# A change to a kernel

A Trainium2 kernel in raw Bass. Each change is traced through the code before it is run; then its result is given, and at the end why.

## The inputs

From the reference program:

~~~python
kernel_name = 'mk_macaron_d1_jaxref_r8_33ad34'
_drawn_inputs = setup_inputs
def setup_inputs(seed: int=0):
    np.random.seed(seed)
    _w = jnp.asarray
    def _L0_attn_setup():
        import jax, jax.numpy as jnp
        import numpy as np
        D_MODEL = 256
        NUM_HEADS = 16
        HEAD_DIM = D_MODEL // NUM_HEADS
        SCALE = HEAD_DIM ** (-0.5)
        ALPHA = 1.0
        key = jax.random.key(seed)
        ks = jax.random.split(key, 9)
        B, T = (2, 256)
        s = 0.02
        w = lambda k: jax.random.normal(k, (D_MODEL, D_MODEL), jnp.float32) * s
        b = lambda k: jax.random.normal(k, (D_MODEL,), jnp.float32) * s
        return {'x': jax.random.normal(ks[0], (B, T, D_MODEL), jnp.float32), 'q_w': w(ks[1]), 'q_b': b(ks[2]), 'k_w': w(ks[3]), 'k_b': b(ks[4]), 'v_w': w(ks[5]), 'v_b': b(ks[6]), 'o_w': w(ks[7]), 'o_b': b(ks[8])}
    _L0_attn_in = _L0_attn_setup()
    def _L0_ffn_setup():
        import jax, jax.numpy as jnp
        import numpy as np
        TOPK = 2
        NORM_TOPK = True
        SCALE = 1.0
        EPS = 1e-09
        key = jax.random.key(seed)
        ks = jax.random.split(key, 9)
        h, i, E = (256, 128, 16)
        std = 0.02
        return {'x': jax.random.normal(ks[0], (1, 256, h), jnp.float32), 'Wr': jax.random.normal(ks[1], (E, h), jnp.float32) * std, 'bias': jnp.zeros((E,), jnp.float32), 'Wg': jax.random.normal(ks[2], (E, h, i), jnp.float32) * std, 'Wu': jax.random.normal(ks[3], (E, h, i), jnp.float32) * std, 'Wd': jax.random.normal(ks[4], (E, i, h), jnp.float32) * std, 'sWg': jax.random.normal(ks[5], (h, i), jnp.float32) * std, 'sWu': jax.random.normal(ks[6], (h, i), jnp.float32) * std, 'sWd': jax.random.normal(ks[7], (i, h), jnp.float32) * std}
    _L0_ffn_in = _L0_ffn_setup()
    _d = {'L0_attn_x': _L0_attn_in['x'], 'L0_attn_q_w': _L0_attn_in['q_w'], 'L0_attn_q_b': _L0_attn_in['q_b'], 'L0_attn_k_w': _L0_attn_in['k_w'], 'L0_attn_k_b': _L0_attn_in['k_b'], 'L0_attn_v_w': _L0_attn_in['v_w'], 'L0_attn_v_b': _L0_attn_in['v_b'], 'L0_attn_o_w': _L0_attn_in['o_w'], 'L0_attn_o_b': _L0_attn_in['o_b'], 'L0_ffn_Wr': _L0_ffn_in['Wr'], 'L0_ffn_bias': _L0_ffn_in['bias'], 'L0_ffn_Wg': _L0_ffn_in['Wg'], 'L0_ffn_Wu': _L0_ffn_in['Wu'], 'L0_ffn_Wd': _L0_ffn_in['Wd'], 'L0_ffn_sWg': _L0_ffn_in['sWg'], 'L0_ffn_sWu': _L0_ffn_in['sWu'], 'L0_ffn_sWd': _L0_ffn_in['sWd']}
    _x0 = _d['L0_attn_x']
    _d['L0_attn_x'] = jax.random.normal(jax.random.fold_in(jax.random.key(seed), 1), (2, 512, 256), dtype=_x0.dtype)
    del _x0
    return _d
def setup_inputs(seed=0):
    import zlib
    import numpy as np
    out = dict(_drawn_inputs(seed))
    spreads = {'L0_ffn_bias': (0.0, 0.8)}
    factors = {'L0_attn_q_w': 8.0,
     'L0_attn_q_b': 64.0,
     'L0_attn_k_w': 8.0,
     'L0_attn_k_b': 22.548,
     'L0_attn_v_b': 8.0,
     'L0_attn_o_b': 2.954,
     'L0_ffn_Wr': 7.39,
     'L0_ffn_Wg': 6.784,
     'L0_ffn_Wu': 6.694,
     'L0_ffn_Wd': 6.69,
     'L0_ffn_sWg': 4.845,
     'L0_ffn_sWu': 4.753,
     'L0_ffn_sWd': 4.769}
    for name, (base, spread) in spreads.items():
        noise = np.random.default_rng([zlib.crc32(name.encode()), seed]).standard_normal(out[name].shape)
        drawn = base * np.exp(spread * noise) if base else spread * noise
        out[name] = jnp.asarray(drawn.astype(out[name].dtype))
    for name, factor in factors.items():
        out[name] = (out[name] * factor).astype(out[name].dtype)
    return out
~~~

## The kernel

This version passes the check below. Parts that the changes do not touch are left out, as marked.

~~~python
from contextlib import ExitStack
import concourse.bass as bass
from concourse import mybir
ALU = mybir.AluOpType
ACT = mybir.ActivationFunctionType
AX = mybir.AxisListType
F32 = mybir.dt.float32
F32R = mybir.dt.float32r
BF16 = mybir.dt.bfloat16
I32 = mybir.dt.int32
U32 = mybir.dt.uint32
P = 128
NEG = -3.0e38
def macaron_kernel(nc, x, q_w, k_w, v_w, o_w, qk_b, v_b, o_b, r_w, r_b, experts, masks, out):
    B, SEQ, D = x.shape
    E = experts.shape[0] - 1
    F = experts.shape[2] // 6
    N = B * SEQ
# ... lines 19 to 21 left out
    H, HD = 16, 16
    QT = SEQ // P
    NB = (2 * N + E * (P - 1)) // P
    G = 4
    NG = B * H // G
    RING = 4
    PEEL = 5
    EPS_LN, EPS_TOP = 1e-5, 1e-9
    WE = KT * 2 * F + D
    GU = 2 * F
# ... lines 32 to 39 stand in the diff
    out_v = out.rearrange("b (t p) d -> p (b t) d", p=P)
    slots_x = nc.dram_tensor("slots_x", (NB * P, XW), F32, kind="Internal").ap()
    results = nc.dram_tensor("results", (2 * 2 * N, D), F32, kind="Internal").ap()
    parts_d = nc.dram_tensor("parts_d", (2, KT, B, 3, P, SEQ), BF16, kind="Internal").ap()
    with ExitStack() as ctx:
        def sb(name, shape, dt=F32, to=ctx):
            return to.enter_context(nc.sbuf_tensor(name, shape, dt))
        def sem(name):
            return ctx.enter_context(nc.semaphore(name))
        bank = [ctx.enter_context(nc.psum_tensor(f"bank{i}", [P, 512], F32)) for i in range(8)]
        wh = sb("wh", [P, E + 1, WE], F32R)
        r0 = ExitStack()
        w_raw = sb("w_raw", [P, E + 1, WE], F32, r0)
        r0.close()
# ... lines 54 to 61 left out
        ident_b = sb("ident_b", [P, P], BF16)
        ones_b = sb("ones_b", [P, P], BF16)
        below_b = sb("below_b", [P, P], BF16)
        stats = sb("stats", [P, NT, 6])
        mv = sb("mv", [P, NT, 2])
        rstd = sb("rstd", [P, NT])
# ... lines 68 to 76 stand in the diff
        vb = sb("vb", [P, D])
        ob = sb("ob", [P, D])
        rb = sb("rb", [P, E])
        dn = sb("dn", [P, E])
        kk = sb("kk", [P, NT])
# ... lines 82 to 89 left out
        base = sb("base", [P, E])
# ... lines 91 to 99 left out
        r0 = ExitStack()
        wa_raw = [sb(f"wa_raw{j}", [P, KT, D], F32, r0) for j in "qkv"]
        r0.close()
        wa_l = [sb(f"wa{j}_l", [P, KT, D], F32R, r1) for j in "qkv"]
        wa = [[sb(f"wa{j}_h", [P, KT, D], F32R, r1), wa_l[j]] for j in range(3)]
        r1.close()
# ... lines 106 to 112 stand in the diff
        yg += [sb(f"yg{i}", [P, 2, D], F32, r0) for i in range(4, NT)]
        r0.close()
        xb = [sb(f"xb{i}", [P, XW], F32, r2) for i in range(RING)]
        yi = [sb(f"yi{i}", [P, 1], U32, r2) for i in range(2 * RING)]
        xT = [[sb(f"xT{j}_{i}", [P, KT, P], F32R, r2) for i in "hl"] for j in range(2)]
# ... lines 118 to 132 left out
        sb("below_xo", [P, 4 * G * SEQ], BF16, r3)
        xo = [sb(f"xo_{i}", [P, KT, SEQ], F32R, r3) for i in "hl"]
        r3.close()
        stk_k, stk_q = [], []
        for i in range(3):
            stk_k.append(sb(f"stk_k{i}", [STD, G, SEQ], BF16))
# ... lines 139 to 145 stand in the diff
        pq = [sb(f"pq{i}", [P, 512], F32, r3) for i in range(2)]
        part = [sb(f"part{j}", [P, 3, SEQ], BF16, r3) for j in range(3)]
        for t in (0, NT // 2):
            part.append(xn[:, t:t + 4, :].rearrange("p t d -> p (t d)")[:, 0:3 * SEQ // 2].bitcast(BF16)
                        .rearrange("p (i t) -> p i t", i=3))
# ... lines 151 to 154 left out
        r0 = ExitStack()
        wo_raw = sb("wo_raw", [P, KT, D], F32, r0)
        r0.close()
        wo = [wo_h, sb("wo_l", [P, KT, D], F32R, r3)]
        r3.close()
        r4.close()
        sb("below_v", [P, 3584], F32)
        V = sb("V", [P, NT, H * VW + 16])
# ... lines 163 to 208 left out
        s_cm0 = sem("s_cm0")
        s_cmb = sem("s_cmb")
        s_was = [sem(f"s_was{i}") for i in range(3)]
        s_wah = sem("s_wah")
        s_wap = sem("s_wap")
# ... lines 214 to 220 stand in the diff
        s_qk = sem("s_qk")
        s_ph = sem("s_ph")
        s_pr = sem("s_pr")
        s_pm = sem("s_pm")
        s_pl = sem("s_pl")
# ... lines 226 to 229 left out
        s_s = sem("s_s")
        s_max = sem("s_max")
# ... lines 232 to 236 left out
        s_exp = sem("s_exp")
# ... lines 238 to 247 left out
        EARLY = 8
        POOL_LOWS = range(2, EARLY)
        VEC_LOWS = [q for q in range(E + 1) if q not in POOL_LOWS]
        NJ = NT + NB
        behind = {0: (3, 0), 2: (3, 384), 1: (4, 0)}
# ... lines 253 to 258 stand in the diff
        def three(eng, to, xs, ws, ins):
            terms = [(k, a, b) for k in range(KT) for a, b in ((0, 0), (0, 1), (1, 0))] if ins is None else ins
            for i, (k, a, b) in enumerate(terms):
                mm = eng.matmul(to, xs(k, a), ws(k, b), start=i == 0, stop=i == len(terms) - 1)
            return mm
# ... lines 264 to 269 left out
        def turned(n, r, i):
            to, at = (xo, 2 * P * r) if n == 2 and r < 2 else (xnT, 2 * P * r)
            return to[i][:, :, at:at + 2 * P]
# ... lines 273 to 279 left out
        def _(sp):
            def load_x(r):
                sp.dma_start(res[:, 2 * r:2 * r + 2, :], x_v[:, 2 * r:2 * r + 2, :]).then_inc(s_x[r], 16)
            def load_expert(q):
                sp.dma_start(w_raw[:, order[q], :], experts[order[q]]).then_inc(s_w[q], 16)
            for r in range(NP_):
                load_x(r)
            sp.dma_start(rw_s[:], r_w).then_inc(s_small, 16)
            sp.dma_start(rb[:], r_b.partition_broadcast(P)).then_inc(s_small, 16)
# ... lines 289 to 298 stand in the diff
            sp.dma_start(slots_x.rearrange("(p a) d -> p a d", p=P),
                         zeros[:, None, :].to_broadcast([P, NB, XW])).then_inc(s_fill, 16)
            for q in range(EARLY, EARLY + 3):
                load_expert(q)
            for q, (gate_sem, count) in zip(range(EARLY + 3, E + 1, 2), ((s_to, 2), (s_sc[0], 8 * NT), (s_to, 3))):
                sp.wait_ge(gate_sem, count)
                load_expert(q)
                load_expert(q + 1)
            def blocks(f):
                def load(q, r):
                    sp.dma_start(xb[r][:], slots_x[bass.ds((q * RING + r) * P, P), :]).then_inc(s_xb[r], 16)
                def step(q, r):
                    sp.wait_ge(s_xt, q * RING + (r + f * NB + 1))
                    sp.wait_ge(s_yi, q * RING + (r + f * NB + 1))
                    load(q + 1, r)
                for i in range(4):
                    sp.wait_ge(s_sc[i], 16 * NT // 2 * (f + 1))
                for b in range(RING):
                    load(0, b)
# ... lines 318 to 324 stand in the diff
                for r in range(NB % RING):
                    step(NB // RING - 1, r)
            def load_results(f):
                for r in range(RING):
                    sp.wait_ge(s_ys[r], 16 * ((NB - r + RING - 1) // RING) * (f + 1))
                rows_v = results.rearrange("(f k t p) d -> f t p k d", f=2, k=2, p=P)
                for t in range(NT):
                    sp.dma_start(yg[t][:], rows_v[f, t]).then_inc(s_yg[t], 16)
            def attention():
                def store_parts(it):
                    sp.wait_ge(s_pl, it + 1)
                    c, m, op = it // 4, it // 2 % 2, it % 2
                    sp.dma_start(parts_d[op, m, c].rearrange("i p t -> p i t"), part[it % 5][:])\
                        .then_inc(s_pd[it], 16)
                def load_stacks(g):
                    c, hg = g // 4, g % 4
                    for it in (4 * c + hg // 2 * 2, 4 * c + hg // 2 * 2 + 1):
                        sp.wait_ge(s_pd[it], 16)
                    if g == 0:
                        sp.wait_ge(s_cmb, NT)
                    if g >= 3:
                        sp.wait_ge(s_st, 3 * G * (g - 2))
                    for op, stk in ((1, stk_k), (0, stk_q)):
                        row = 0
                        for a, n in ((0, 3), (1, 2), (2, 1)):
                            src = parts_d[op, hg // 2, c].rearrange("i (d h) t -> d i h t", d=HD)
                            src = src[:, :, hg % 2 * G:(hg % 2 + 1) * G, :].rearrange("d i h t -> d i (h t)")
                            src = src[:, a:a + 1, :].to_broadcast([HD, n, G * SEQ]) if op else src[:, 0:n, :]
                            dst = stk[g % 3][row:row + n * HD, :, :].rearrange("p h t -> p (h t)")
# ... lines 354 to 365 stand in the diff
                load_stacks(0)
# ... lines 367 to 373 stand in the diff
                    store_parts(it)
                store_maxima(0)
                load_stacks(2)
                store_maxima(1)
# ... lines 378 to 386 left out
            for t in range(NT):
                sp.wait_ge(s_cmb, NT + t + 1)
                sp.dma_start(out_v[:, t, :], res[:, t, :]).then_inc(s_out, 16)
            sp.wait_ge(s_out, 16 * NT)
        @block.gpsimd
        def _(pool):
            steps = [0]
            def link(ins):
                steps[0] += 1
                ins.then_inc(s_pool, 1)
                pool.wait_ge(s_pool, steps[0])
# ... lines 398 to 401 left out
            pool.affine_select(out=ident[:], in_=ident[:], compare_op=ALU.not_equal, fill=1.0, base=0,
                               pattern=[[-1, P]], channel_multiplier=1).then_inc(s_const, 1)
            link(pool.iota(iota_i[:, 0:E], pattern=[[-1, E]], base=E, channel_multiplier=0))
            link(pool.tensor_copy(dn[:], iota_i[:, 0:E]))
            link(pool.iota(iota_i[:, 0:NT], pattern=[[P, NT]], base=0, channel_multiplier=0))
            link(pool.tensor_copy(kk[:], iota_i[:, 0:NT]))
            link(pool.iota(iota_i[0:1, 0:NB], pattern=[[P, NB]], base=0, channel_multiplier=0))
            link(pool.tensor_copy(bno[:], iota_i[0:1, 0:NB]))
            link(pool.memset(lt[:], float(P)))
            link(pool.affine_select(out=lt[:], in_=lt[:], compare_op=ALU.is_gt, fill=0.0, base=0,
                                    pattern=[[1, E], [-1, E]], channel_multiplier=0))
            link(pool.memset(ones_b[:], 1.0))
            link(pool.affine_select(out=below_b[:], in_=ones_b[:], compare_op=ALU.is_gt, fill=0.0, base=0,
# ... lines 415 to 420 stand in the diff
                pool.tensor_tensor(wl[:, e, :], w_raw[:, e, :], wh[:, e, :].bitcast(F32), ALU.subtract)\
                    .then_inc(s_wlo_p, 1)
            def scatter(f):
                for k in range(2):
                    for half in range(2):
                        tiles = range(half * NT // 2, (half + 1) * NT // 2)
                        if k:
                            pool.wait_ge(s_sc[half], 16 * len(tiles) * (f + 1))
                        elif half == 0:
                            pool.wait_ge(s_xn, NP_ * (2 * f + 1))
                        pool.tensor_copy(xn[:, tiles[0]:tiles[-1] + 1, D].bitcast(I32),
                                         to_row[:, 2 * f + k, tiles[0]:tiles[-1] + 1]).then_inc(s_to, 1)
# ... lines 433 to 436 left out
                        for t in tiles:
# ... lines 438 to 455 left out
            pool.tensor_scalar(qkb[:, 0, :], qkb[:, 0, :], HD ** -0.5, None, ALU.mult).then_inc(s_qkb, 1)
# ... lines 457 to 460 left out
            for it in range(8):
                pool.wait_ge(s_pm, it + 1)
                pool.tensor_tensor(part[it % 5][:, 2, :], pq[it % 2][:], part[it % 5][:, 1, :], ALU.subtract)\
                    .then_inc(s_pl, 1)
            for t in range(NT):
                pool.tensor_tensor(res[:, t, :], res[:, t, :], ob[:], ALU.add).then_inc(s_resb, 1)
# ... lines 467 to 472 left out
            pool.tensor_tensor(wo[1][:], raw, wo[0][:].bitcast(F32), ALU.subtract).then_inc(s_wo, 1)
# ... lines 474 to 476 left out
        def _(act):
# ... lines 478 to 481 left out
            def split_high(q):
                act.wait_ge(s_w[q], 16)
                act.activation(wh[:, order[q], :], w_raw[:, order[q], :], ACT.Copy).then_inc(s_whi, 1)
            def deviation(n, r):
                act.wait_ge(s_mv, NP_ * n + r + 1)
                act.activation(dev[:, 2 * r:2 * r + 2], mv[:, 2 * r:2 * r + 2, 1], ACT.Sqrt, bias=eps[:])\
                    .then_inc(s_dev, 1)
            def turn_high(n, r):
                act.wait_ge(s_tr, number(n, r))
                src = turn_bank(n, r)[:].rearrange("p (k t) -> p k t", k=KT)
                act.activation(turned(n, r, 0), src, ACT.Copy).then_inc(s_thi, 1)
# ... lines 493 to 497 left out
            def hidden_high(j, par, first):
# ... lines 499 to 501 left out
                act.activation(hT[par][0][:], bank[4 + par][:, 0:P], ACT.Copy).then_inc(s_hth, 1)
            def logits_out(f, i):
                act.wait_ge(s_rt, 2 * f + i + 1)
                act.activation(lgT[:, i * 512:(i + 1) * 512], bank[4 + i][0:E, :], ACT.Copy).then_inc(s_lt, 1)
            def ffn(f):
                load_table(ACT.Exp)
                act.wait_ge(s_lg, f + 1)
                act.activation(pr[:], lg[:], ACT.Exp).then_inc(s_ex, 1)
# ... lines 510 to 513 left out
                for i in range(NT + 2):
                    if i < NT:
                        hidden(f * NJ + i, (f * NJ + i) % 2, i < 2 and not f)
                    if 0 <= i - 1 < NT:
                        hidden_high(f * NJ + i - 1, (f * NJ + i - 1) % 2, i - 1 < 2 and not f)
                    if f == 0 and EARLY + i <= E:
# ... lines 520 to 528 stand in the diff
                        act.wait_ge(s_xt, f * NB + b + 1)
                        if b < 2:
                            act.wait_ge(s_gu, j - 1)
                        act.activation(xT[b % 2][0][:], bank[b % 2][:, 0:D].rearrange("p (k t) -> p k t", k=KT),
                                       ACT.Copy).then_inc(s_xth, 1)
# ... lines 534 to 538 left out
                if f == 0:
                    for j in range(3):
                        act.wait_ge(s_was[j], 16)
                        act.activation(wa[j][0][:], wa_raw[j][:], ACT.Copy, scale=1.0 if j else HD ** -0.5)\
# ... lines 543 to 545 left out
            for r in range(NP_ + 2):
                if r < NP_:
                    deviation(0, r)
                if r == 2:
                    act.wait_ge(s_small, 80)
                    act.activation(rw[0][:], rw_s[:], ACT.Copy).then_inc(s_rw, 1)
# ... lines 552 to 560 left out
            def part_high(it):
# ... lines 562 to 565 left out
                act.activation(part[it % 5][:, 0, :], bank[2 + it % 2][:], ACT.Identity, bias=qkb[:, op, m:m + 1])\
# ... lines 567 to 573 left out
            def part_middle(it):
                act.wait_ge(s_pr, it + 1)
                act.activation(part[it % 5][:, 1, :], pq[it % 2][:], ACT.Copy).then_inc(s_pm, 1)
# ... lines 577 to 592 left out
            load_table(ACT.Exp)
            def out_of_v(g):
                act.wait_ge(s_pv, g + 1)
                if g >= 2:
                    act.wait_ge(s_otr, g - 1)
                if g == 0:
# ... lines 599 to 612 stand in the diff
                    turn_high(2, n - (NH - LEAD))
            load_table(ACT.Sqrt)
            for r in range(2):
                deviation(2, r)
            out_of_v(NG - 1)
# ... lines 618 to 627 left out
        def _(pe):
            def turn(n, r):
                if r >= 2 and n < 2:
                    pe.wait_ge(s_tlo, number(n, r - 2))
                for k in range(KT):
                    for t in range(2):
                        mm = pe.transpose(turn_bank(n, r)[:, (2 * k + t) * P:(2 * k + t + 1) * P],
                                          xn[:, 2 * r + t, k * P:(k + 1) * P], ident[:])
                mm.then_inc(s_tr, 1)
# ... lines 637 to 651 left out
            def logits(n, r):
                pe.wait_ge(s_tlo, number(n, r))
                mm = three(pe, bank[4 + r // 2][0:E, r % 2 * 2 * P:(r % 2 + 1) * 2 * P],
                           lambda k, a: rw[a][:, k, :],
                           lambda k, b: xnT[b][:, k, 2 * r * P:2 * (r + 1) * P], None)
                if r % 2:
                    mm.then_inc(s_rt, 1)
            def logits_turn(f, i):
                pe.wait_ge(s_lt, 2 * f + i + 1)
                for t in range(4 * i, 4 * i + 4):
                    mm = pe.transpose(bank[6][:, t * E:(t + 1) * E], lgT[:, t * P:(t + 1) * P], ident[0:E, 0:E])
                mm.then_inc(s_lr, 1)
            def ffn(f):
                pe.wait_ge(s_oh, f + 1)
                flat = ohs[:].rearrange("p t e -> p (t e)")
                for t in range(NT):
                    mm = pe.matmul(bank[4][:, 0:E], ones_b[:], flat[:, t * E:(t + 1) * E], start=t == 0,
                                   stop=t == NT - 1)
                mm.then_inc(s_cnt, 1)
                pe.matmul(bank[3][:, 0:NT * E], below_b[:], flat, start=True, stop=False, skip_group_check=True)
                for s in range(1, NT):
                    mm = pe.matmul(bank[3][:, s * E:NT * E], ones_b[:], flat[:, 0:(NT - s) * E], start=False,
                                   stop=s == NT - 1, skip_group_check=True)
                mm.then_inc(s_rk, 1)
# ... lines 676 to 695 left out
                at = {}
                pe.wait_ge(s_bex, f + 1)
                def step(b, live):
                    j, n = f * NJ + NT + b, f * NB + b
                    if b % RING == 0 and b < NB:
                        regs = [pe.alloc_register(f"expert{f}_{i}") for i in range(b, min(b + RING, NB))]
                        pe.load(regs, bexi[0:1, b:b + len(regs)])
                        for i, reg in enumerate(regs):
                            at[b + i] = pe.snap(reg, donate=True, min_val=0, max_val=(E - 1) * WE)
                    if live[0]:
# ... lines 706 to 708 left out
                        for k in range(KT):
                            mm = pe.transpose(bank[b % 2][:, k * P:(k + 1) * P],
                                              xb[b % RING][:, k * P:(k + 1) * P], ident[:])
                        mm.then_inc(s_xt, 1)
                    if live[1]:
                        pe.wait_ge(s_xtl, n)
                        gate_up(j - 1, (j - 1) % 2, b - 1 >= 2, lambda k, a: xT[(b - 1) % 2][a][:, k, :],
                                lambda k, c: whl[c][:, bass.ds(at[b - 1] + k * GU, GU)])
                    if live[2]:
                        hidden_turn(j - 2, j % 2, b - 2 >= 2)
                    if live[3]:
                        if f or b >= 5:
                            pe.wait_ge(s_ye, n - 4)
                        down(j - 3, (j - 3) % 2, lambda c: whl[c][:, bass.ds(at[b - 3] + KT * GU, D)])
# ... lines 723 to 734 left out
            def v_products(tiles):
                for t in tiles:
                    if t >= QT:
                        pe.wait_ge(s_v, t - QT + 1)
                    three(pe, bank[v_bank[t]][:, 0:D], rows(t), lambda k, b: wa[2][b][:, k, :], None)\
                        .then_inc(s_vp, 1)
            def qk_product(it):
                c, m, op = it // 4, it // 2 % 2, it % 2
                if it >= 2:
# ... lines 744 to 757 stand in the diff
                    pe.wait_ge(s_mr[g % 2], 16 * (g // 2 + 1))
                if n >= 1:
# ... lines 760 to 770 stand in the diff
                        if b == 2 + i:
                            mm = pe.matmul(bank[b][:, at:at + SEQ - (j + 1) * P], q[:, u, j * P:(j + 1) * P],
                                           k[:, u, (j + 1) * P:SEQ], start=True, stop=True)
                mm.then_inc(s_st, 1)
            def maxima_turn(g):
# ... lines 776 to 778 left out
                pe.transpose(bank[7][:].bitcast(BF16)[0:2 * G * QT, 0:P], negm[g % 2][:].rearrange("p a n -> p (a n)"),
                             ident_b[:]).then_inc(s_mt, 1)
            def times_v(g, j, behind_it):
                c, hg = g // 4, g % 4
                if (j, behind_it) == (0, False):
                    pe.wait_ge(s_exp, 3 * G * (g + 1))
                    if g >= 1:
                        pe.wait_ge(s_ot, g)
                lo, hi, at = ((j + 1) * P, SEQ, off[j]) if behind_it else (j * P, (j + 1) * P, j * P)
                for u in range(G):
                    n, h = G * g + u, G * hg + u
                    mm = pe.matmul(bank[6][32 * u:32 * u + 32, lo:hi], V[:, c * QT + j, h * VW:h * VW + 32],
                                   ct[n % 6][:, at:at + hi - lo], start=j == 0, stop=not behind_it,
                                   skip_group_check=True)
                if j == QT - 1:
                    mm.then_inc(s_pv, 1)
            v_steps = {(0, 1): ((0, False),), (0, 2): ((0, True),), (0, 3): ((1, False),),
                       (1, 0): ((1, True),), (1, 1): ((2, False), (2, True)), (1, 2): ((3, False),)}
            def out_turn(g):
# ... lines 798 to 801 left out
                for i in range(QT):
                    mm = pe.transpose(bank[7][:, i * P:(i + 1) * P], osb[g % 2][:, i * P:(i + 1) * P], ident[:])
                mm.then_inc(s_otr, 1)
# ... lines 805 to 815 left out
            pe.wait_ge(s_tlo, 2 * NP_)
            for it in (4, 5):
                qk_product(it)
            v_products(range(QT, NT))
            pe.wait_ge(s_v, NT)
# ... lines 821 to 830 stand in the diff
                own = (lambda k, a: xo[a][:, k, t * P:(t + 1) * P]) if t < QT else rows(t)
                three(pe, bank[o_bank[t // QT][t % 2]][:, 0:D], own, lambda k, b: wo[b][:, k, :], None)\
# ... lines 833 to 843 stand in the diff
                        maxima_turn(ahead // G - 1)
                    if n >= G:
                        for j, behind_it in v_steps.get((n % G, i), ()):
                            times_v(n // G - 1, j, behind_it)
                if n == NH + 3:
                    pe.wait_ge(s_xn, 2 * NP_ + 1)
                    turn(3, 0)
                if n % G == 3 and n > G:
# ... lines 852 to 858 stand in the diff
                    pe.wait_ge(s_tlo, 2 * NP_ + 2)
                    pe.wait_ge(s_wo, 1)
                    project(0)
                    project(1)
                if n == NH - LEAD + 4:
# ... lines 864 to 886 left out
        def _(dve):
            steps = [0]
            def link(ins):
                steps[0] += 1
                ins.then_inc(s_dv, 1)
                dve.wait_ge(s_dv, steps[0])
            def split_low(i):
# ... lines 894 to 896 left out
                dve.tensor_tensor(wl[:, e, :], w_raw[:, e, :], wh[:, e, :].bitcast(F32), ALU.subtract)\
                    .then_inc(s_wlo_v, 1)
            def statistics(r):
                for t in (2 * r, 2 * r + 1):
                    ins = dve.bn_stats(stats[:, t, :], res[:, t, :])
                link(ins)
                for t in (2 * r, 2 * r + 1):
                    ins = dve.bn_aggr(mv[:, t, :], stats[:, t, :])
                ins.then_inc(s_mv, 1)
            def normal_rows(n, r):
                dve.wait_ge(s_dev, NP_ * n + r + 1)
                link(dve.reciprocal(rstd[:, 2 * r:2 * r + 2], dev[:, 2 * r:2 * r + 2]))
                for t in (2 * r, 2 * r + 1):
                    ins = dve.tensor_scalar(xn[:, t, 0:D], res[:, t, :], mv[:, t, 0:1], rstd[:, t:t + 1],
                                            ALU.subtract, ALU.mult)
                ins.then_inc(s_xn, 1)
            def turn_low(n, r):
                dve.wait_ge(s_thi, number(n, r))
                src = turn_bank(n, r)[:].rearrange("p (k t) -> p k t", k=KT)
                dve.tensor_tensor(turned(n, r, 1), src, turned(n, r, 0).bitcast(F32), ALU.subtract).then_inc(s_tlo, 1)
            def over_e(a):
                return a.unsqueeze(2).to_broadcast([P, NT, E])
            def over_t(a):
                return a[:, None, :].to_broadcast([P, NT, E])
            def route(f):
# ... lines 922 to 925 left out
                link(tt(lg[:], bank[6][:, 0:NT * E].rearrange("p (t e) -> p t e", e=E), over_t(rb[:]), ALU.add))
                link(red(mx[:], lg[:], AX.X, ALU.max))
                tt(lg[:], lg[:], over_e(mx[:]), ALU.subtract).then_inc(s_lg, 1)
                dve.wait_ge(s_ex, f + 1)
                for k in range(2):
                    src = pr
                    if k:
                        link(dve.scalar_tensor_tensor(out=lg[:].rearrange("p t e -> p (t e)"),
                                                      in0=oh[:, 0].rearrange("p t e -> p (t e)"), scalar=-4.0,
                                                      in1=pr[:].rearrange("p t e -> p (t e)"), op0=ALU.mult,
                                                      op1=ALU.add))
                        src = lg
                    link(red(top[:, k, :], src[:], AX.X, ALU.max))
                    link(tt(tmp[:], src[:], over_e(top[:, k, :]), ALU.is_equal))
                    link(tt(tmp[:], tmp[:], over_t(dn[:]), ALU.mult))
                    link(red(fst[:], tmp[:], AX.X, ALU.max))
                    link(tt(oh[:, k], over_t(dn[:]), over_e(fst[:]), ALU.is_equal))
                tt(ohs[:], oh[:, 0], oh[:, 1], ALU.add).then_inc(s_oh, 1)
                link(red(mx[:], pr[:], AX.X, ALU.add))
# ... lines 945 to 947 left out
                link(tt(cnt, bank[4][:, 0:E].unsqueeze(2).to_broadcast([P, E, NT]),
                        kk[:, None, :].to_broadcast([P, E, NT]), ALU.is_gt))
                link(red(nblk[:], cnt, AX.X, ALU.add))
                before = big[:, 0:E * E].rearrange("p (e g) -> p e g", g=E)
                link(tt(before, nblk[:, None, :].to_broadcast([P, E, E]), lt[:], ALU.mult))
                link(red(base[:], before, AX.X, ALU.add))
                dve.wait_ge(s_rk, f + 1)
                link(tt(tmp[:], bank[3][:, 0:NT * E].rearrange("p (t e) -> p t e", e=E), over_t(base[:]), ALU.add))
                for k in range(2):
                    link(tt(oh[:, k], oh[:, k], tmp[:], ALU.mult))
                    with nc.allow_low_precision(reason="sums of whole numbers, exact in float32"):
                        red(slot[:, k], oh[:, k], AX.X, ALU.add).then_inc(s_slot, 1)
                link(tt(incl[0:1, 0:E - 1], base[0:1, 1:E], base[0:1, 1:E], ALU.max))
                ends = big[0:1, 0:NB * (E - 1)].rearrange("p (b e) -> p b e", e=E - 1)
                link(tt(ends, incl[:, None, 0:E - 1].to_broadcast([1, NB, E - 1]),
                        bno[:].unsqueeze(2).to_broadcast([1, NB, E - 1]), ALU.is_le))
                with nc.allow_low_precision(reason="sums of whole numbers, exact in float32"):
                    link(red(bex[:], ends, AX.X, ALU.add))
                dve.tensor_scalar(bexi[:, 0:NB], bex[:], float(WE), None, ALU.mult).then_inc(s_bex, 1)
                link(tt(top[:], top[:], rsum[:, None, :].to_broadcast([P, 2, NT]), ALU.mult))
                link(tt(fst[:], top[:, 0, :], top[:, 1, :], ALU.add))
                link(dve.tensor_scalar(fst[:], fst[:], EPS_TOP, None, ALU.add))
                link(dve.reciprocal(rsum[:], fst[:]))
                link(dve.scalar_tensor_tensor(out=gate[:], in0=top[:], scalar=0.5,
                                              in1=rsum[:, None, :].to_broadcast([P, 2, NT]),
                                              op0=ALU.mult, op1=ALU.mult))
            def times_up(j, par, first):
# ... lines 975 to 977 left out
                dve.tensor_tensor(hm[par][:], sg[par][:], bank[2 + par][:, F:GU], ALU.mult).then_inc(s_hm, 1)
            def hidden_low(j, par):
                dve.wait_ge(s_hth, j + 1)
                dve.tensor_tensor(hT[par][1][:], bank[4 + par][:, 0:P], hT[par][0][:].bitcast(F32), ALU.subtract)\
                    .then_inc(s_htl, 1)
            def ffn(f):
                route(f)
                for i in range(NT + 3):
# ... lines 986 to 990 left out
                    if 0 <= i - 3 < NT:
                        dve.wait_ge(s_y, j - 2)
                        dve.scalar_tensor_tensor(out=res[:, i - 3, :], in0=bank[6 + (j - 3) % 2][:, 0:D], scalar=0.5,
                                                 in1=res[:, i - 3, :], op0=ALU.mult, op1=ALU.add).then_inc(s_ysh, 1)
                    if f == 0 and i + 2 < len(VEC_LOWS):
                        split_low(i + 2)
                def step(b, live):
                    j = f * NJ + NT + b
                    if live[0]:
                        dve.wait_ge(s_xth, f * NB + b + 1)
                        dve.tensor_tensor(xT[b % 2][1][:], bank[b % 2][:, 0:D].rearrange("p (k t) -> p k t", k=KT),
                                          xT[b % 2][0][:].bitcast(F32), ALU.subtract).then_inc(s_xtl, 1)
# ... lines 1003 to 1014 left out
                if f == 0:
                    for j in range(3):
                        dve.wait_ge(s_wah, j + 1)
                        dve.scalar_tensor_tensor(out=wa[j][1][:], in0=wa_raw[j][:], scalar=1.0 if j else HD ** -0.5,
                                                 in1=wa[j][0][:].bitcast(F32), op0=ALU.mult, op1=ALU.subtract)\
                            .then_inc(s_wap, 1)
            def combine(f, r, ks=(0, 1)):
                for k in ks:
                    for t in (2 * r, 2 * r + 1):
# ... lines 1024 to 1027 left out
                        dve.scalar_tensor_tensor(out=res[:, t, :], in0=yg[t][:, k, :],
                                                 scalar=gate[:, k, t:t + 1], in1=res[:, t, :], op0=ALU.mult,
                                                 op1=ALU.add).then_inc((s_cm0, s_cmb)[k], 1)
            def loaded(r):
                dve.wait_ge(s_x[r], 16)
            def router_low():
                dve.wait_ge(s_small, 80)
                dve.wait_ge(s_rw, 1)
                dve.tensor_tensor(rw[1][:], rw_s[:], rw[0][:].bitcast(F32), ALU.subtract).then_inc(s_rw, 1)
# ... lines 1037 to 1049 left out
            def part_rest(it):
# ... lines 1051 to 1054 left out
                dve.scalar_tensor_tensor(out=pq[it % 2][:], in0=bank[2 + it % 2][:], scalar=qkb[:, op, m:m + 1],
                                         in1=part[it % 5][:, 0, :], op0=ALU.add, op1=ALU.subtract)\
                    .then_inc(s_pr, 1)
            def v_rows(tiles):
                for t in tiles:
                    dve.wait_ge(s_vp, t + 1)
                    to = V[:, t, 0:H * VW].rearrange("p (h w) -> p h w", w=VW)[:, :, 0:HD]
                    dve.tensor_tensor(to, bank[v_bank[t]][:, 0:D].rearrange("p (h w) -> p h w", w=HD),
                                      vb[:].rearrange("p (h w) -> p h w", w=HD), ALU.add).then_inc(s_v, 1)
# ... lines 1064 to 1083 left out
            part_rest(1)
            normal_rows(1, 3)
            turn_low(1, 2)
            part_rest(2)
            part_rest(3)
# ... lines 1089 to 1109 stand in the diff
                if g == 0:
                    dve.wait_ge(s_pd[3], 16)
                    dve.wait_ge(s_pd[4], 16)
                dve.wait_ge(s_otr, g + 1)
                src = bank[7][:].rearrange("p (i u w) -> p i u w", i=QT, w=32)
                link(dve.reciprocal(rc[:], src[:, :, :, HD]))
                to = att[:, c * QT:(c + 1) * QT, hg * G * HD:(hg + 1) * G * HD].rearrange("p i (u w) -> p i u w", w=HD)
                dve.tensor_tensor(to, src[:, :, :, 0:HD], rc[:].unsqueeze(3).to_broadcast([P, QT, G, HD]), ALU.mult)\
                    .then_inc(s_att, 1)
            def maxima_out(n):
                if n % G == 0 and G <= n <= NH:
                    g = n // G - 1
                    dve.wait_ge(s_mt, g + 1)
# ... lines 1123 to 1135 stand in the diff
            def projected(r):
                for t in (2 * r, 2 * r + 1):
                    dve.wait_ge(s_o, t + 1)
                    dve.tensor_tensor(res[:, t, :], bank[o_bank[t // QT][t % 2]][:, 0:D], res[:, t, :], ALU.add)\
                        .then_inc(s_res2, 1)
                dve.wait_ge(s_res2, 2 * r + 2)
# ... lines 1142 to 1151 stand in the diff
                    negated(ahead // G)
                if n == NH + G:
                    for r in range(2):
                        normal_rows(2, r)
                if n % G == 0 and n >= 2 * G:
                    normalise(n // G - 2)
                if n == NH - LEAD + 1:
# ... lines 1159 to 1161 left out
                if n - (NH - LEAD + 4) in (0, 1):
                    projected(n - (NH - LEAD + 4))
                    statistics(n - (NH - LEAD + 4))
# ... lines 1165 to 1177 left out
_INS = ["x", "q_w", "k_w", "v_w", "o_w", "qk_b", "v_b", "o_b", "r_w", "r_b", "experts", "masks"]
def _by_partition(a):
    return a.reshape(-1, P, a.shape[1]).transpose(1, 0, 2)
def _masks():
    import numpy as np
    p, c = np.arange(P)[:, None], np.arange(512)[None]
    behind = np.where(c - 384 <= p, c - 384.0 - p, NEG)
    diagonal = np.where(p <= c[:, :P], p - 1.0 * c[:, :P], NEG)
# ... lines 1186 to 1188 left out
    rows[1] = -P * np.maximum(tile - 1, 0)
# ... lines 1190 to 1195 left out
def kernel(**inputs):
# ... lines 1197 to 1211 left out
    given["masks"] = _masks()
# ... lines 1213 to 1221 left out
~~~

## The check

Each version is built for the chip and then run in the instruction-level simulator with its race detector on. The run must end, and the outputs must be finite and agree with the reference within bounds. A version can fail by a data race, a semaphore race, a deadlock, NaN or inf, wrong values, a read of memory that it has not written, or a refusal by the build. The simulator fills memory that was never written with NaN and refuses most reads of bytes that still belong to an earlier tile. The race detector takes semaphore waits and drains, with what follows from them, as order. Queue order serves between TensorE's matmuls and transposes, except in the row-tile case below; on another engine it does not order a compute instruction's write after an earlier compute instruction's read, whatever the distance. It also counts as data races, when nothing orders them, two engines on one PSUM bank and 32-partition quadrant, reads included; two matmuls from different row tiles of one tiling mode into one bank and quadrant; and two Pool instructions in which different Q7 cores both read or both write the same 16 partitions, the cores being counted from each operand's start partition. A wait on an engine's compute instruction covers its earlier compute instructions. Most reads of SBUF or PSUM bytes last written under another tensor's name are refused, padding included.

## Change 1, to the kernel above

~~~diff
--- before.py
+++ after.py
@@ -32,8 +32,10 @@
     XW = D + 1
     NOWHERE = 1 << 29
     STK = 6 * HD
-    STM = STK + 2
-    STD = STM + 3
+    STM = STK + 3
+    STD = STM + 2
+    MW = 10
+    SB = 3
     VW = HD + 1
     assert (P, KT, F, NB, QT) == (128, 2, 128, 31, 4)
     x_v = x.rearrange("b (t p) d -> p (b t) d", p=P)
@@ -68,9 +70,8 @@
         dev = sb("dev", [P, NT])
         warm = sb("warm", [P, 8])
         eps = sb("eps", [P, 1])
-        dec = sb("dec", [P, SEQ + 1])
-        dec_b = dec[:, SEQ:SEQ + 1]
-        dec_d = sb("dec_d", [P, P], BF16)
+        hide_t = sb("hide_t", [P, P], BF16)
+        hide_s = sb("hide_s", [P, P], BF16)
         rows_k = sb("rows_k", [3, SEQ], BF16)
         rows_q = sb("rows_q", [5, SEQ], BF16)
         qkb = sb("qkb", [P, 2, KT])
@@ -106,7 +107,7 @@
         ct = [sb(f"ct{i}", [P, 1280]) for i in range(6)]
         r2 = ExitStack()
         r0 = ExitStack()
-        masks_s = sb("masks_s", [P, P + SEQ], F32, r0)
+        rows_s = sb("rows_s", [5, SEQ], F32, r0)
         r0.close()
         yg = [sb(f"yg{i}", [P, 2, D], F32, r2) for i in range(4)]
         r0 = ExitStack()
@@ -139,7 +140,7 @@
             stk_q.append(sb(f"stk_q{i}", [STD, G, SEQ], BF16))
         r4 = ExitStack()
         negm = [sb(f"negm{i}", [P, 2, G * QT], BF16, r4) for i in range(2)]
-        mmax = [sb(f"mmax{i}", [P, G * QT], F32, r4) for i in range(2)]
+        mmax = [sb(f"mmax{i}", [P, G, MW], F32, r4) for i in range(2)]
         mT = [sb(f"mT{i}", [2 * G * QT, P], BF16, r4) for i in range(2)]
         rc = sb("rc", [P, QT, G], F32, r4)
         r3 = ExitStack()
@@ -214,7 +215,7 @@
         s_qkb = sem("s_qkb")
         s_vone = sem("s_vone")
         s_msk = sem("s_msk")
-        s_dcy = sem("s_dcy")
+        s_hide = sem("s_hide")
         s_row = sem("s_row")
         s_dec = sem("s_dec")
         s_resb = sem("s_resb")
@@ -253,6 +254,7 @@
         off = [512, 1024, 896]
         LEAD = 6
         s_bank = [0, 1, 5]
+        s_tiles = [(3,), (2, 0), (1,)]
         v_bank = [4, 6, 5, 7] * 2
         o_bank = [(5, 1), (2, 3)]
         NH = B * H
@@ -289,10 +291,10 @@
             sp.dma_start(qkb[:], qk_b).then_inc(s_small, 16)
             sp.dma_start(vb[:], v_b.partition_broadcast(P)).then_inc(s_small, 16)
             sp.dma_start(ob[:], o_b.partition_broadcast(P)).then_inc(s_small, 16)
-            at = SEQ + 1
-            sp.dma_start(masks_s[:, 0:P], masks[:, at:at + P]).then_inc(s_msk, 16)
-            sp.dma_start(masks_s[0:3, P:P + SEQ], masks[0:3, at + P:at + P + SEQ]).then_inc(s_msk, 16)
-            sp.dma_start(masks_s[32:37, P:P + SEQ], masks[3:8, at + P:at + P + SEQ]).then_inc(s_msk, 16)
+            at = SEQ + 1 + P
+            sp.dma_start(rows_s[0:2, :], masks[0:2, at:at + SEQ]).then_inc(s_msk, 16)
+            sp.dma_start(rows_s[2:3, :], masks[6:7, at:at + SEQ]).then_inc(s_msk, 16)
+            sp.dma_start(rows_s[3:5, :], masks[3:5, at:at + SEQ]).then_inc(s_msk, 16)
             for q in range(EARLY):
                 load_expert(q)
             sp.wait_ge(s_zero, 3)
@@ -318,7 +320,6 @@
                 if f == 0:
                     for j, w in enumerate((q_w, k_w, v_w)):
                         sp.dma_start(wa_raw[j][:], w).then_inc(s_was[j], 16)
-                    sp.dma_start(dec[:], masks[:, 0:at]).then_inc(s_dcy, 16)
                 with sp.Fori(0, NB // RING - 1) as n:
                     for r in range(RING):
                         step(n, r)
@@ -354,12 +355,12 @@
                             sp.dma_start(dst, src).then_inc(s_stk[g % 3], 16)
                             row += n * HD
                 def decay_rows(i):
-                    for to, own in ((stk_k[i][STM:STD, :, :], rows_k), (stk_q[i][STK:STD, :, :], rows_q)):
+                    for to, own in ((stk_k[i][STK:STM, :, :], rows_k), (stk_q[i][STK:STD, :, :], rows_q)):
                         n = own.shape[0]
                         sp.dma_start(to, own[:, None, :].to_broadcast([n, G, SEQ])).then_inc(s_dec, 16)
                 def store_maxima(g):
                     sp.wait_ge(s_mts, g + 1)
-                    dst = stk_k[g % 3][STK:STM, :, :].rearrange("a u (i t) -> a (u i) t", t=P)
+                    dst = stk_k[g % 3][STM:STD, :, :].rearrange("a u (i t) -> a (u i) t", t=P)
                     sp.dma_start(dst, mT[g % 2][:]).then_inc(s_mr[g % 2], 16)
                 for it in (0, 1):
                     store_parts(it)
@@ -367,7 +368,8 @@
                 for it in (2, 3, 4):
                     store_parts(it)
                 load_stacks(1)
-                sp.wait_ge(s_row, 3)
+                sp.wait_ge(s_row, 1)
+                sp.wait_ge(s_hide, 3)
                 for i in range(3):
                     decay_rows(i)
                 for it in (5, 6, 7):
@@ -415,6 +417,15 @@
                                     pattern=[[1, P]], channel_multiplier=-1))
             pool.tensor_copy(ident_b[:], ident[:]).then_inc(s_const, 1)
             link(pool.iota(to_row[:], pattern=[[P, 4 * NT]], base=0, channel_multiplier=1))
+            link(pool.memset(hide_t[:], 0.0))
+            link(pool.memset(hide_s[:], 0.0))
+            link(pool.memset(rows_k[:], -1.0))
+            pool.affine_select(out=hide_t[:], in_=hide_t[:], compare_op=ALU.is_ge, fill=NEG, base=0,
+                               pattern=[[1, P]], channel_multiplier=-1).then_inc(s_hide, 1)
+            pool.affine_select(out=hide_s[:], in_=hide_s[:], compare_op=ALU.is_ge, fill=NEG, base=0,
+                               pattern=[[-1, P]], channel_multiplier=1).then_inc(s_hide, 1)
+            pool.affine_select(out=rows_k[:], in_=rows_k[:], compare_op=ALU.not_equal, fill=-1.0 * P, base=-2,
+                               pattern=[[0, SEQ]], channel_multiplier=1).then_inc(s_hide, 1)
             def split_low(q):
                 e = order[q]
                 pool.wait_ge(s_whi, q + 1)
@@ -520,9 +531,7 @@
                         split_high(EARLY + i)
                 if f == 0:
                     act.wait_ge(s_msk, 48)
-                    act.activation(dec_d[:], masks_s[:, 0:P], ACT.Copy).then_inc(s_row, 1)
-                    act.activation(rows_k[:], masks_s[0:3, P:P + SEQ], ACT.Copy).then_inc(s_row, 1)
-                    act.activation(rows_q[:], masks_s[32:37, P:P + SEQ], ACT.Copy).then_inc(s_row, 1)
+                    act.activation(rows_q[:], rows_s[:], ACT.Copy).then_inc(s_row, 1)
                 def step(b, live):
                     j = f * NJ + NT + b
                     if live[0]:
@@ -599,14 +608,12 @@
                     for it in range(3, 8):
                         act.wait_ge(s_pd[it], 16)
                 act.activation(osb[g % 2][:], bank[6][:], ACT.Copy).then_inc(s_ot, 1)
-            act.wait_ge(s_dcy, 16)
             for n in range(NH):
                 for i, (a, b) in enumerate(((0, 512), (512, 1024), (1024, 1280))):
                     act.wait_ge(s_st, 3 * n + i + 1)
                     if n >= 6 and i == 0:
                         act.wait_ge(s_pv, (n - 6) // G + 1)
-                    act.activation(ct[n % 6][:, a:b], bank[2 + i][:, 0:b - a], ACT.Exp, bias=dec_b if i else 0.0)\
-                        .then_inc(s_exp, 1)
+                    act.activation(ct[n % 6][:, a:b], bank[2 + i][:, 0:b - a], ACT.Exp).then_inc(s_exp, 1)
                 if n % G == 2 and n > G:
                     out_of_v(n // G - 1)
                 if n - (NH - LEAD) in (0, 1):
@@ -744,14 +751,26 @@
                     pe.wait_ge(s_pr, it - 1)
                 three(pe, bank[2 + it % 2][:], lambda k, a: wa[op][a][:, k, m * P:(m + 1) * P],
                       lambda k, b: xnT[b][:, k, c * SEQ:(c + 1) * SEQ], None).then_inc(s_qk, 1)
-            def score(n, i):
-                g, u, num = n // G, n % G, QT * n + QT - 1 - i
-                if n % G == 0 and i == QT - 1:
+            def score(n, third):
+                g, u, num = n // G, n % G, SB * n + third
+                if n == 0 and part == 0:
+                    pe.wait_ge(s_dec, 96)
+                    pe.wait_ge(s_hide, 2)
+                if n % G == 0 and part == 0:
                     pe.wait_ge(s_stk[g % 3], 96 * (g // 3 + 1))
-                if num >= 3:
-                    pe.wait_ge(s_max, num - 2)
-                pe.matmul(bank[s_bank[num % 3]][:, 0:(i + 1) * P], stk_k[g % 3][0:STK, u, i * P:(i + 1) * P],
-                          stk_q[g % 3][0:STK, u, 0:(i + 1) * P], start=True, stop=True).then_inc(s_s, 1)
+                if n:
+                    pe.wait_ge(s_max, num - SB + 1)
+                to, q, k = bank[s_bank[third]], stk_q[g % 3], stk_k[g % 3]
+                tiles = s_tiles[third]
+                at = 0
+                for j, i in enumerate(tiles):
+                    pe.matmul(to[:, at:at + (i + 1) * P], k[0:STM, u, i * P:(i + 1) * P],
+                              q[0:STM, u, 0:(i + 1) * P], start=j == 0, stop=False, skip_group_check=True)
+                    at += (i + 1) * P
+                hidden_at = (tiles[0]) * P
+                pe.matmul(to[:, hidden_at:hidden_at + len(tiles) * P], ident_b[:],
+                          hide_s[:, None, :].to_broadcast([P, len(tiles), P]), start=False, stop=True,
+                          skip_group_check=True).then_inc(s_s, 1)
             def scores_t(n, i):
                 g, u = n // G, n % G
                 if n % G == 0 and i == 0:
@@ -760,11 +779,11 @@
                     pe.wait_ge(s_exp, 3 * (n - 1) + i + 1)
                 q, k = stk_q[g % 3], stk_k[g % 3]
                 if i == 0:
-                    pe.matmul(bank[2][:], ident_b[:], dec_d[:, None, :].to_broadcast([P, QT, P]), start=True,
+                    pe.matmul(bank[2][:], ident_b[:], hide_t[:, None, :].to_broadcast([P, QT, P]), start=True,
                               stop=False, skip_group_check=True)
                     for j in range(QT):
                         tile = slice(j * P, (j + 1) * P)
-                        mm = pe.matmul(bank[2][:, tile], q[0:STM, u, tile], k[0:STM, u, tile], start=False,
+                        mm = pe.matmul(bank[2][:, tile], q[:, u, tile], k[:, u, tile], start=False,
                                        stop=True, skip_group_check=True)
                 else:
                     for j, (b, at) in behind.items():
@@ -821,10 +840,9 @@
             for n in range(4):
                 if n < 2:
                     qk_product(6 + n)
-                for i in range(QT):
-                    score(n, QT - 1 - i)
+                for third in range(SB):
+                    score(n, third)
             pe.wait_ge(s_pr, 8)
-            pe.wait_ge(s_row, 1)
             def project(t):
                 if t >= 2:
                     pe.wait_ge(s_res2, t - 1)
@@ -833,11 +851,9 @@
                     .then_inc(s_o, 1)
             for n in range(G - LEAD, NH + G):
                 ahead = n + LEAD
-                if n == 0:
-                    pe.wait_ge(s_dec, 96)
                 for i in range(QT):
-                    if 0 <= ahead < NH:
-                        score(ahead, QT - 1 - i)
+                    if 0 <= ahead < NH and i < SB:
+                        score(ahead, i)
                     if 0 <= n < NH and i:
                         scores_t(n, i - 1)
                     if i == 1 and ahead % G == 0 and G <= ahead <= NH:
@@ -852,7 +868,7 @@
                     out_turn(n // G - 1)
                 if n == NH - LEAD:
                     pe.wait_ge(s_att, 4)
-                    pe.wait_ge(s_max, QT * NH)
+                    pe.wait_ge(s_max, SB * NH)
                     for r in range(2):
                         turn(2, r)
                 if n == NH - LEAD + 2:
@@ -1089,21 +1105,25 @@
             turn_low(1, 3)
             dve.wait_ge(s_vone, 1)
             v_rows(range(QT))
-            def maximum(n, i):
-                g, num = n // G, QT * n + QT - 1 - i
-                dve.wait_ge(s_s, num + 1)
-                w = (i + 1) * P
-                s_i = bank[s_bank[num % 3]][:, 0:w]
-                dve.tensor_tensor_reduce(s_i, s_i, dec[:, SEQ - w:SEQ], 1.0, NEG,
-                                         ALU.add, ALU.max, mmax[g % 2][:, n % G * QT + i:n % G * QT + i + 1])\
-                    .then_inc(s_max, 1)
+            def maximum(n, third):
+                g = n // G
+                dve.wait_ge(s_s, SB * n + third + 1)
+                to, s_i = mmax[g % 2][:, n % G, :], bank[s_bank[third]]
+                if part == 1:
+                    ins = dve.tensor_reduce(to[:, 0:4], s_i[:].rearrange("p (a b) -> p a b", b=P), AX.X, ALU.max)
+                else:
+                    i = s_tiles[third][0]
+                    ins = dve.tensor_reduce(to[:, 3 + 2 * i:4 + 2 * i], s_i[:, 0:(i + 1) * P], AX.X, ALU.max)
+                ins.then_inc(s_max, 1)
             def negated(g):
                 if g >= 2:
                     dve.wait_ge(s_mt, g - 1)
-                dve.wait_ge(s_max, QT * G * (g + 1))
-                link(dve.tensor_scalar(negm[g % 2][:, 0, :], mmax[g % 2][:], -1.0, None, ALU.mult))
-                dve.scalar_tensor_tensor(out=negm[g % 2][:, 1, :], in0=mmax[g % 2][:], scalar=-1.0,
-                                         in1=negm[g % 2][:, 0, :], op0=ALU.mult, op1=ALU.subtract)\
+                dve.wait_ge(s_max, SB * G * (g + 1))
+                link(dve.tensor_reduce(mmax[g % 2][:, :, 7], mmax[g % 2][:, :, 0:3], AX.X, ALU.max))
+                four = mmax[g % 2][:, :, 3:MW:2]
+                high, low = (negm[g % 2][:, a, :].rearrange("p (u i) -> p u i", i=QT) for a in range(2))
+                link(dve.tensor_scalar(high, four, -1.0, None, ALU.mult))
+                dve.scalar_tensor_tensor(out=low, in0=four, scalar=-1.0, in1=high, op0=ALU.mult, op1=ALU.subtract)\
                     .then_inc(s_nm, 1)
             def normalise(g):
                 c, hg = g // 4, g % 4
@@ -1123,13 +1143,12 @@
                     if g >= 2:
                         dve.wait_ge(s_mr[g % 2], 16 * (g // 2))
                     dve.tensor_copy(mT[g % 2][:], bank[7][:].bitcast(BF16)[0:2 * G * QT, 0:P]).then_inc(s_mts, 1)
-            dve.wait_ge(s_dcy, 16)
             part_rest(4)
             part_rest(5)
             v_rows(range(QT, NT))
             for n in range(4):
-                for i in range(QT):
-                    maximum(n, QT - 1 - i)
+                for third in range(SB):
+                    maximum(n, third)
                 if n < 2:
                     part_rest(6 + n)
             negated(0)
@@ -1142,10 +1161,10 @@
             for n in range(G - LEAD, NH + G + 1):
                 ahead = n + LEAD
                 if 0 <= ahead < NH:
-                    for i in range(QT):
-                        if i == 2:
+                    for i in range(SB):
+                        if i == 1:
                             maxima_out(ahead)
-                        maximum(ahead, QT - 1 - i)
+                        maximum(ahead, i)
                 else:
                     maxima_out(ahead)
                 if ahead % G == G - 1 and ahead < NH:
~~~

### Trace

1. Hunks in order.
 - Constants: `STM` 98→99, `STD` stays 101; `MW = 10` and `SB = 3` are new.
 - `dec`, `dec_b` and `dec_d` go; `hide_t` and `hide_s` come (bf16, 128x128).
 - `masks_s` becomes `rows_s` [5, 512]; `mmax` becomes [P, 4, 10].
 - `s_dcy` becomes `s_hide`; `s_tiles` is new.
 - SP: three loads into `rows_s`, the `dec` load dropped, decay rows moved to 96:99 of `stk_k` and maxima to 99:101, plus waits on `s_row` and `s_hide`.
 - Pool: memsets and three selects for `hide_t`, `hide_s` and `rows_k`.
 - ACT: one copy into `rows_q`; the `dec_b` bias and the `s_dcy` wait go.
 - PE: `score(n, third)` on banks 0, 1, 5; `scores_t` uses `hide_t` and all 101 rows; the `s_row` wait and the `s_dec` wait in the main loop go.
 - DVE: `maximum(n, third)` by `tensor_reduce`, `negated` over strided columns, loops over `SB`, and the `s_dcy` wait goes.

2. Space and shapes. `dec` (2052 B) and `dec_d` (256 B) leave, while the two hide tiles take 512 B. Two `mmax` tiles grow from 64 to 160 B each, 192 B in all. `rows_s` is 2048 B against 2560 B. The total shrinks, so no sum is needed.

3. Inputs of the new rows. `rows_s[0:2]`, `[2:3]` and `[3:5]` fill five partitions, each adding 16 to `s_msk`. `act.wait_ge(s_msk, 48)` takes all three before `act.activation(rows_q[:], rows_s[:], ACT.Copy)`. SP then waits `s_row` 1 before `decay_rows`. Every row of `rows_q` has a writer and an order.

4. Pool constants. The three memsets are linked, so each is complete before its in-place select. Each select increments `s_hide`, and SP's `s_hide` 3 comes before `decay_rows` reads `rows_k`. That select fills partition 2 (base -2, channel multiplier 1, `not_equal`) with -128 and keeps -1 elsewhere. `decay_rows` copies three rows into 96:99 and five rows into `stk_q` 96:101, matching `STM` - `STK` = 3 and `STD` - `STK` = 5.

5. Score layout. `tiles` is (3,), (2, 0) or (1,).
 - Third 0: columns 0:512, hidden part at 384:512, the diagonal of tile 3.
 - Third 1: tile 2 at 0:384 and tile 0 at 384:512; hidden part at 256:512, covering both diagonals.
 - Third 2: columns 0:256, hidden part at 128:256.
 
 Each group starts with one `start=True`, which by the Trainium skill's PSUM page clears the whole bank's written bits. The later matmul at 384 finds clear bits and overwrites; the hide matmul then accumulates. The layout holds.

6. Bank reuse. `num` = 3n + third and the wait is `s_max >= num - 2`. For n = 1, third 0 that is 1, the maximum of (0, 0), in the same bank 0. For n = 63, third 2, `num` = 191 and the wait is 189, which is (62, 2). Each reuse is covered, and `s_max` ends at 192 = `SB * NH`.

7. The guards in `score`. The signature is `def score(n, third):`, yet the guards read `if n == 0 and part == 0:` and `if n % G == 0 and part == 0:`. Which object is `part` there? It is not a parameter. The enclosing function has `part = [sb(f"part{j}", ...) for j in range(3)]`, and two more tiles are appended. So the name resolves, and no NameError stops the build. A list compared with 0 is False on every call. Hence neither `pe.wait_ge(s_dec, 96)` nor `pe.wait_ge(s_hide, 2)` nor `pe.wait_ge(s_stk[g % 3], 96 * (g // 3 + 1))` is ever emitted. No printed line in the PE block rebinds the name.

8. Does another wait cover the stacks? The removed line `if n == 0: pe.wait_ge(s_dec, 96)` in the main loop was the other `s_dec` wait. Before `score(0, 0)`, PE waits `s_v` NT and then, in `qk_product(6)`, `s_pr` 5. Those are DVE increments, about parts and V rows. The loads of `stk_k[0]` and `stk_q[0]` are SP DMAs incrementing `s_stk[0]`, and the decay rows increment `s_dec`. No DVE instruction printed before those increments waits on either semaphore; `s_pd` is raised only by the stores into `parts_d`.

9. First trip, then. `score(0, 0)` reads `stk_k[0][0:99, 0, 384:512]` and `stk_q[0][0:99, 0, 0:512]`. SP writes rows 0:96 by six DMAs in `load_stacks(0)`, and rows 96 up in `decay_rows(0)`, which is issued only after `store_parts(4)`, `load_stacks(1)` and the `s_row` and `s_hide` waits. By the Trainium skill's DMA page, the order an author has is the full count on the completion semaphore; PE takes no such count here. Each of these write and read pairs is unordered, whichever lands first in simulated time. If the decay DMAs are late, rows 96:99 have not been filled either.

10. Middle and last trips. `score(16, 0)`, group 4, reads slot 1, refilled by `load_stacks(4)`; again there is no `s_stk[1]` wait. `score(60, 0)`, group 15, reads slot 0 likewise. `scores_t` does wait `s_mr`, but that concerns the maxima store. It comes after the group's first scores and cannot order reads already made.

11. Same name on DVE. `if part == 1:` in `maximum` is also False always. For third 1 the else branch takes `i = 2` and reduces columns 0:384 into column 7. Columns 0:4, written only by the skipped branch, never receive a value: third 0 writes column 9 and third 2 writes column 5. `negated` then reads `mmax[g % 2][:, :, 0:3]` and column 3 through `3:MW:2`. This is a read of unwritten bytes, or of bytes under an older name, certain as well. It happens after four heads' scores, so later than step 9.

12. Other changed places. With the intended branches, columns 3, 5, 7, 9 would map to tiles 0 to 3, so the indexing is sound. `hide_t` in `scores_t` is ordered through `s_mr`, since SP passed `s_hide` 3 before `store_maxima(0)`. The Exp without bias needs no `dec`, so dropping the `s_dcy` waits leaves no reader unguarded.

13. Weighing. Two certain faults come from one leftover name. The missing `s_stk` and `s_dec` waits are met first, at `score(0, 0)`, as a PE read against DMA writes of the stacks with nothing between them. The unwritten `mmax` columns follow at `negated(0)`. An unfilled decay row could be reported at the first score instead, depending on timing, but the unordered pair exists on every schedule. The forecast is a data race on the stacks.

Verdict before the run: it fails with a data race (chance of passing: 2 in 100).

### Result

The version read memory that it had not written, or went out of bounds.

~~~text
RuntimeError: Attempt to read data for sbuf tensor stk_k0 (id: 115) accessed memory that's potentially conflicting with
  - yg0 (line 48, 
~~~

## Trying a fix

Steps 7 to 9 name this fault: the guards test `part`, a list of tiles, so `score(0, 0)` reads `stk_k0` before its loads, while bytes still belong to `yg0`; the message is cut after line 48. Step 11's `part == 1` is the same slip. Each must test `third`.

~~~diff
--- before.py
+++ after.py
@@ -754,8 +754,8 @@
             def score(n, third):
                 g, u, num = n // G, n % G, SB * n + third
-                if n == 0 and part == 0:
+                if n == 0 and third == 0:
                     pe.wait_ge(s_dec, 96)
                     pe.wait_ge(s_hide, 2)
-                if n % G == 0 and part == 0:
+                if n % G == 0 and third == 0:
                     pe.wait_ge(s_stk[g % 3], 96 * (g // 3 + 1))
                 if n:
@@ -1110,5 +1110,5 @@
                 dve.wait_ge(s_s, SB * n + third + 1)
                 to, s_i = mmax[g % 2][:, n % G, :], bank[s_bank[third]]
-                if part == 1:
+                if third == 1:
                     ins = dve.tensor_reduce(to[:, 0:4], s_i[:].rearrange("p (a b) -> p a b", b=P), AX.X, ALU.max)
                 else:
~~~

PE now takes `s_dec` 96, `s_hide` 2 and the group's 96 per `s_stk` before its first score, and third 1 fills columns 0:4 of `mmax`. The earlier `s_dec` wait should not deadlock: SP needs parts 0 to 4, whose products precede it on PE. Six DMAs of 16 match each count. The main risk left is the values in `rows_q`, since the rows of `masks` are partly left out. Chance of passing: 87 in 100.

The patched version passed the check.

The run confirms that the three renamed tests suffice together; none was tried alone, and the patched version was not run on a chip. The patch cures the fault: the two guards in `score` restore the intended waits on the DMAs, and the test in `maximum` restores the branch for third 1. It gives up no part of the change. Of the products of parts 0 to 4 that the forecast relies on, only that of part 4 is printed before `score(0, 0)`; those of 0 to 3 are likely in left-out lines. The cut message does not show whether the bytes of `yg0` lay under rows 0:96 or under the decay rows.

## Why change 1 failed

The rule against reading bytes last written under another tensor's name, which the check states, decides the case. Before the change, `i == QT - 1` guarded the `s_stk` wait, `score` read only rows 0:96, and the `s_dec` wait stood in the main loop before `scores_t`. A chip would meet the fault too: by the Trainium skill's DMA page, only the full semaphore count says that data has landed, so PE may multiply stale bytes.

The trace in hindsight. Steps 7 to 9 found the cause; step 13 chose the wrong kind. It ranked the race above the stale read, though it granted that an unfilled row could be reported at the first score, depending on timing.

Step 9 is right that the pairs are unordered, but it stopped at "whichever lands first in simulated time". The printed code showed the danger: `stk_k` is allocated after `r3.close()`, in space that earlier stacks may have used, and the decay DMAs sit behind `store_parts(4)` and `load_stacks(1)` on SP, while PE's printed waits there, on `s_v` and `s_pr`, cover none of those DMAs. Step 9 mentioned unfilled rows but not the earlier tile whose bytes they might still be.

Step 11's second fault is real from the code, but no run reported it; the patched version mends it along with the first. Steps 6 and 10 miscounted the trips: `NH = B * H` is 2 x 16 = 32, not 64. The last `num` is 95, with a wait for 93, which is (30, 2); `s_max` ends at 96; and the last group is 7, whose first score is `score(28, 0)` on slot 1, so there is no `score(60, 0)` and no group 15. The conclusions of both steps hold with these numbers. Columns 9, 7 and 5 in step 11 stand on a recount.

To carry over. When a guard is rewritten, check what each name in it refers to: one that is meant as the parameter may resolve to an outer object without an error. If a wait on a DMA vanishes and the destination reuses an earlier tile's bytes, compare when the DMA is issued with what the reader still waits on before forecasting a race over a stale read.
